# A change to a kernel

A Trainium2 kernel in Tile for eight cores. Each change is traced through the code before it is run; then its result is given, and at the end why.

## The inputs

From the reference program:

~~~python
kernel_name = 'mk_perceiver_d1_seqx_r4_56fbec'
~~~

The reference program's inputs, by name, type and shape, before any split over the cores:

~~~text
x: bfloat16 [128, 32, 256]
ctx_1024: bfloat16 [128, 257, 256]
L0_xattn_Wq: bfloat16 [256, 256]
L0_xattn_bq: bfloat16 [256]
L0_xattn_Wk: bfloat16 [256, 256]
L0_xattn_bk: bfloat16 [256]
L0_xattn_Wv: bfloat16 [256, 256]
L0_xattn_bv: bfloat16 [256]
L0_xattn_Wo: bfloat16 [256, 256]
L0_xattn_bo: bfloat16 [256]
L0_attn_in_w: bfloat16 [512, 256]
L0_attn_in_b: bfloat16 [512]
L0_attn_conv_w: bfloat16 [512, 1, 3]
L0_attn_conv_b: bfloat16 [512]
L0_attn_x_proj_w: bfloat16 [80, 512]
L0_attn_x_proj_b: bfloat16 [80]
L0_attn_dt_w: bfloat16 [512, 64]
L0_attn_dt_b: bfloat16 [512]
L0_attn_A_log: bfloat16 [512, 16]
L0_attn_D_param: bfloat16 [512]
L0_attn_out_w: bfloat16 [256, 512]
L0_attn_out_b: bfloat16 [256]
L0_ffn_w_gate: bfloat16 [1024, 256]
L0_ffn_w_up: bfloat16 [1024, 256]
L0_ffn_w_down: bfloat16 [256, 1024]
~~~

## The kernel

This version passes the check below.

~~~python
import concourse.bass as bass
from concourse import mybir
_BF = mybir.dt.bfloat16
_F16 = mybir.dt.float16
_F32 = mybir.dt.float32
_A = mybir.AluOpType
_F = mybir.ActivationFunctionType
_X = mybir.AxisListType.X
def input_shard_spec():
    ax = ("core_a", "core_b", "hbm")
    return {"x": (ax, None, None), "ctx_1024": (ax, None, None)}
def kernel(tc, ins, outs):
    nc = tc.nc
    x, ctx, out = ins["x"], ins["ctx_1024"], outs[0]
    V, S, G, T, D = nc.vector, nc.scalar, nc.gpsimd, nc.tensor, nc.sync
    NB, L, C = 16, 32, 256
    NT = 4
    with (
        tc.sbuf_pool(name="cst", bufs=1) as cp,
        tc.sbuf_pool(name="wk", bufs=2) as wp,
        tc.psum_pool(name="ps", bufs=2) as pp,
        tc.tile_pool(name="dr", bufs=1, space=bass.MemoryType.DRAM) as dp,
    ):
        pA_cm = tc.sbuf_pool(name="pA", bufs=1)
        pA = pA_cm.__enter__()
        def sa(shape, dt, name):
            return pA.tile(shape, dt, name=name)
        def sb(shape, dt, name):
            return cp.tile(shape, dt, name=name)
        def pbank(name="mm", bufs=5):
            return pp.tile([128, 512], _F32, name=name, tag=name, bufs=bufs)
        def ptr(name="tp", dt=_BF, bufs=3):
            return pp.tile([128, 1024], dt, name=name, tag="tp", bufs=bufs)
        def ldw(eng, name, key, pat, shape, mk=sa, **kw):
            t = mk(shape, _BF, name)
            eng.dma_start(out=t[:], in_=ins[key].rearrange(pat, **kw))
            return t
        ms = tc.manual_schedule()
        ms.__enter__()
        x_sb = sa([128, NT, C], _BF, "x_sb")
        xv = x.rearrange("b (t l) c -> l b t c", t=NT)
        for l in range(8):
            (S if l in (0, 3, 6) else D if l in (1, 4, 7) else G).dma_start(out=x_sb[l * 16:(l + 1) * 16, :, :], in_=xv[l])
        ident = sb([128, 128], _BF, "ident")
        G.memset(ident[:], 1.0)
        G.affine_select(out=ident[:], in_=ident[:], pattern=[[-1, 128]], compare_op=_A.is_equal,
                        fill=0.0, base=0, channel_multiplier=1)
        half = sb([128, 4], _F32, "half")
        G.memset(half[:], -0.5)
        wq = ldw(S, "wq", "L0_xattn_Wq", "(k p) c -> p k c", [128, 2, C], p=128)
        wk = ldw(S, "wkk", "L0_xattn_Wk", "(k p) c -> p k c", [128, 2, C], p=128)
        ctx_sb = sa([128, NB, 2, C], _BF, "ctx_sb")
        for g in range(4):
            D.dma_start(out=ctx_sb[:, g * 4:(g + 1) * 4],
                        in_=ctx[g * 4:(g + 1) * 4, 0:256, :].rearrange("b (p j) c -> p b j c", j=2))
        ctl = sa([16, C], _BF, "ctl")
        sm = sb([128, 104], _BF, "sm")
        with nc.allow_non_contiguous_dma(reason="small bias columns"):
            G.dma_start(out=sm[:, 92:94], in_=ins["L0_xattn_bq"].rearrange("(k p) -> p k", p=128))
        G.dma_start(out=ctl[:], in_=ctx[:, 256, :])
        G.dma_start(out=sm[:, 0:64], in_=ins["L0_attn_A_log"].rearrange("(p k) n -> p (k n)", k=4))
        G.dma_start(out=sm[:, 64:76], in_=ins["L0_attn_conv_w"].rearrange("(p k) o w -> p (k o w)", k=4))
        wo = ldw(D, "wo", "L0_xattn_Wo", "(k p) c -> p k c", [128, 2, C], p=128)
        wv = ldw(D, "wv", "L0_xattn_Wv", "(k p) c -> p k c", [128, 2, C], p=128)
        inw = ldw(D, "inw", "L0_attn_in_w", "(p k) c -> p k c", [128, 4, C], k=4)
        xpw = ldw(D, "xpw", "L0_attn_x_proj_w", "a b -> a b", [80, 512])
        dtw = ldw(D, "dtw", "L0_attn_dt_w", "(p k) c -> p k c", [128, 4, 64], k=4)
        outw = ldw(D, "outw", "L0_attn_out_w", "(k p) d -> p k d", [128, 2, 512], p=128)
        wg = ldw(D, "wg", "L0_ffn_w_gate", "(p k) c -> p k c", [128, 8, C], mk=sb, k=8)
        wu = ldw(D, "wu", "L0_ffn_w_up", "(p k) c -> p k c", [128, 8, C], mk=sb, k=8)
        wd = ldw(D, "wd", "L0_ffn_w_down", "(k p) i -> p k i", [128, 2, 1024], mk=sb, p=128)
        def ln_bn(src):
            st = wp.tile([128, 6], _F32, name="st", tag="st", bufs=4)
            V.bn_stats(st[:], src)
            return st
        def ln_stats(src, k, mvt):
            V.bn_aggr(mvt[:, k, :], ln_bn(src)[:])
        def ln_rstd(mvt, rs, a, b):
            V.tensor_scalar(rs[:, a:b], mvt[:, a:b, 1], 1e-5, None, _A.add)
            G.tensor_tensor(rs[:, a:b], rs[:, a:b], half[:, a:b], _A.pow)
        xnT = sa([128, 2, 512], _BF, "xnT")
        mva = sa([128, NT, 2], _F32, "mva")
        rsa = sa([128, NT], _F32, "rsa")
        ctl128 = sa([128, C], _BF, "ctl128")
        V.memset(ctl128[:], 0.0)
        sts = [ln_bn(x_sb[:, t, :]) for t in range(NT)]
        for t in range(NT):
            V.bn_aggr(mva[:, t, :], sts[t][:])
        ln_rstd(mva, rsa, 0, NT)
        q = G
        q.dma_start(out=sm[:, 76:80], in_=ins["L0_attn_in_b"].rearrange("(p k) -> p k", k=4))
        q.dma_start(out=sm[:, 80:84], in_=ins["L0_attn_conv_b"].rearrange("(p k) -> p k", k=4))
        q.dma_start(out=sm[:, 84:88], in_=ins["L0_attn_dt_b"].rearrange("(p k) -> p k", k=4))
        q.dma_start(out=sm[:, 88:92], in_=ins["L0_attn_D_param"].rearrange("(p k) -> p k", k=4))
        with nc.allow_non_contiguous_dma(reason="small bias columns"):
            q.dma_start(out=sm[:, 94:96], in_=ins["L0_xattn_bv"].rearrange("(k p) -> p k", p=128))
            q.dma_start(out=sm[0:80, 96:97], in_=ins["L0_attn_x_proj_b"].rearrange("(p o) -> p o", o=1))
        ctlb = sa([128, 4, C], _BF, "ctlb")
        for b in range(4):
            G.dma_start(out=ctlb[b * 32:(b + 1) * 32, :, :],
                        in_=ctx.rearrange("(g b) s c -> b s g c", b=4)[b, 256:257].broadcast_to([32, 4, C]))
        bob = sa([128, C], _BF, "bob")
        q.dma_start(out=bob[:], in_=ins["L0_xattn_bo"].rearrange("(o c) -> o c", o=1).broadcast_to([128, C]))
        oub = sb([128, C], _BF, "oub")
        q.dma_start(out=oub[:], in_=ins["L0_attn_out_b"].rearrange("(o c) -> o c", o=1).broadcast_to([128, C]))
        identh = sb([128, 128], _F16, "identh")
        G.tensor_copy(identh[:], ident[:])
        onesf = sb([128, 128], _F32, "onesf")
        G.memset(onesf[:], 1.0)
        hp = sa([128, 4, 34 * 16], _BF, "hp")
        for h in range(4):
            G.memset(hp[:, h, 0:16], 0.0)
            G.memset(hp[:, h, 33 * 16:34 * 16], 0.0)
        dtT = sb([80, 4, 128], _BF, "dtT")
        G.memset(dtT[:], 0.0)
        neg192 = sb([128, 1], _F32, "neg192")
        G.memset(neg192[:], -192.0)
        neg1536 = sb([128, 1], _F32, "neg1536")
        G.memset(neg1536[:], -1536.0)
        def w4(dst, pt):
            return dst
        m1 = sa([128, 2, C], _BF, "m1")
        ps = pbank()
        for k in range(2):
            for o in range(2):
                T.matmul(ps[:, k * 256:(k + 1) * 256], wq[:, o, k * 128:(k + 1) * 128], wk[:, o, :],
                         start=(o == 0), stop=(o == 1))
        S.activation(m1[:].rearrange("p k c -> p (k c)"), ps[:], _F.Copy, scale=1.0 / 16.0)
        ctT = sa([128, 2, NB, 258], _BF, "ctT")
        def ctx_tr(b2, eng):
            pt = ptr()
            ptv = pt[:].rearrange("p (k b j t) -> p k b j t", k=2, b=2, j=2)
            for k in range(2):
                for b in range(2):
                    for j in range(2):
                        T.transpose(ptv[:, k, b, j, :], ctx_sb[:, b2 * 2 + b, j, k * 128:(k + 1) * 128], ident[:])
            pt4 = pt[:].rearrange("p (k b s) -> p k b s", k=2, b=2)
            if eng is V:
                V.tensor_copy(ctT[:, :, b2 * 2:b2 * 2 + 2, 0:256], pt4)
            else:
                S.activation(ctT[:, :, b2 * 2:b2 * 2 + 2, 0:256], pt4, _F.Copy)
        ctx_tr(0, S)
        ctx_tr(1, S)
        pt = ptr()
        ptv = pt[:].rearrange("p (k t) -> p k t", k=2)
        for t in range(NT):
            xn = pA.tile([128, C], _BF, name="xn", tag="xn", bufs=4)
            V.tensor_scalar(xn[:], x_sb[:, t, :], mva[:, t, 0:1], rsa[:, t:t + 1], _A.subtract, _A.mult)
            for k in range(2):
                T.transpose(ptv[:, k, t * 128:(t + 1) * 128], xn[:, k * 128:(k + 1) * 128], ident[:])
        V.tensor_copy(xnT[:, 0, :], pt[:, 0:512])
        S.activation(xnT[:, 1, :], pt[:, 512:1024], _F.Copy)
        qb = sb([128, 2], _F32, "qb")
        ps = pbank()
        for k in range(2):
            for o in range(2):
                T.matmul(ps[:, k:k + 1], wk[:, o, k * 128:(k + 1) * 128], sm[:, 92 + o:93 + o],
                         start=(o == 0), stop=(o == 1))
        V.tensor_scalar(qb[:], ps[:, 0:2], 1.0 / 16.0, None, _A.mult)
        ctx_tr(2, V)
        qT = sa([128, 2, 512], _BF, "qT")
        for k in range(2):
            ps = pbank()
            for c in range(2):
                T.matmul(ps[:], m1[:, c, k * 128:(k + 1) * 128], xnT[:, c, :], start=(c == 0), stop=(c == 1))
            if k == 0:
                S.activation(qT[:, k, :], ps[:], _F.Identity, bias=qb[:, k:k + 1])
            else:
                V.tensor_scalar(qT[:, k, :], ps[:], qb[:, k:k + 1], None, _A.add)
        ctx_tr(3, S)
        V.tensor_copy(ctl128[0:16, :], ctl[:])
        pt = ptr()
        for k in range(2):
            T.transpose(pt[:, k * 128:(k + 1) * 128], ctl128[:, k * 128:(k + 1) * 128], ident[:])
        for k in range(2):
            V.tensor_copy(ctT[:, k, :, 256], pt[:, k * 128:k * 128 + 16])
        sf = sb([128, 104], _F32, "sf")
        V.tensor_copy(sf[:, 0:96], sm[:, 0:96])
        V.tensor_copy(sf[0:80, 96:97], sm[0:80, 96:97])
        negA = sb([128, 64], _F32, "negA")
        S.activation(negA[:], sf[:, 0:64], _F.Exp)
        G.tensor_scalar(negA[:], negA[:], -1.0, 0.0, _A.mult, _A.add)
        xb = sa([128, NT, C], _F32, "xb")
        for t in range(NT):
            G.tensor_tensor(xb[:, t, :], x_sb[:, t, :], bob[:], _A.add)
        diag = sb([128, 12, 128], _BF, "diag")
        diagA = sb([128, 64, 128], _BF, "diagA")
        for k in range(4):
            for w in range(3):
                G.tensor_scalar(diag[:, k * 3 + w, :], ident[:], sf[:, 64 + k * 3 + w:65 + k * 3 + w], 1.0, _A.mult, _A.mult)
        attT = sa([128, 2, 512], _BF, "attT")
        P, sr, PT, at, lt = [], [], [], [], []
        for g in range(4):
            ps = pbank()
            for b in range(4):
                for k in range(2):
                    T.matmul(ps[b * 32:(b + 1) * 32, 0:257],
                             qT[:, k, :].rearrange("p (l b) -> p b l", b=16)[:, g * 4 + b, :],
                             ctT[:, k, g * 4 + b, 0:257], start=(k == 0), stop=(k == 1),
                             tile_position=(0, b * 32))
            if g < 2:
                ctx_tr(g * 2 + 4, V)
                ctx_tr(g * 2 + 5, S)
            nm = sa([128, 1], _F32, "nm%d" % g)
            V.tensor_reduce(nm[:], ps[:, 0:257], _X, _A.max, negate=True)
            P.append(sa([128, 258], _BF, "P%d" % g))
            sr.append(sa([128, 2], _F32, "sr%d" % g))
            S.activation(P[g][:, 0:257], ps[:, 0:257], _F.Exp, bias=nm[:], accum_out=sr[g][:, 0:1])
        woT = sa([128, 2, C], _BF, "woT")
        wovT = sa([128, 2, C], _BF, "wovT")
        bvb = sa([128, 2, 128], _BF, "bvb")
        def pt_stage(g):
            pt = ptr()
            for j in range(2):
                T.transpose(pt[:, j * 128:(j + 1) * 128], P[g][:, j * 128:(j + 1) * 128], ident[:])
            PT.append(pA.tile([128, 2, 128], _BF, name="PT", tag="PT", bufs=4))
            V.tensor_copy(PT[g][:].rearrange("p j t -> p (j t)"), pt[:, 0:256])
            V.tensor_copy(sr[g][:, 1:2], P[g][:, 256:257])
            V.reciprocal(sr[g][:, 0:1], sr[g][:, 0:1])
            V.tensor_tensor(sr[g][:, 1:2], sr[g][:, 1:2], sr[g][:, 0:1], _A.mult)
            lt.append(pA.tile([128, C], _BF, name="lt", tag="lt", bufs=4))
            G.tensor_scalar(lt[g][:], ctlb[:, g, :], sr[g][:, 1:2], 1.0, _A.mult, _A.mult)
        def av_stage(g):
            ps2 = pbank()
            for b in range(4):
                for j in range(2):
                    T.matmul(ps2[b * 32:(b + 1) * 32, 0:256], PT[g][:, j, b * 32:(b + 1) * 32],
                             ctx_sb[:, g * 4 + b, j, :], start=(j == 0), stop=(j == 1),
                             tile_position=(0, b * 32))
            at.append(pA.tile([128, C], _BF, name="at", tag="at", bufs=4))
            V.scalar_tensor_tensor(at[g][:], ps2[:, 0:256], sr[g][:, 0:1], lt[g][:], _A.mult, _A.add)
        def at_stage(g):
            pt = ptr()
            for k in range(2):
                T.transpose(pt[:, k * 128:(k + 1) * 128], at[g][:, k * 128:(k + 1) * 128], ident[:])
            S.activation(attT[:].rearrange("p k (l b) -> p k b l", b=16)[:, :, g * 4:(g + 1) * 4, :],
                         pt[:, 0:256].rearrange("p (k b l) -> p k b l", k=2, b=4), _F.Copy)
        pt_stage(0)
        pt_stage(1)
        pt_stage(2)
        av_stage(0)
        pt_stage(3)
        av_stage(1)
        at_stage(0)
        av_stage(2)
        at_stage(1)
        av_stage(3)
        pt = ptr()
        for m in range(2):
            for o in range(2):
                T.transpose(pt[:, m * 256 + o * 128:m * 256 + (o + 1) * 128], wo[:, o, m * 128:(m + 1) * 128], ident[:])
        S.activation(woT[:].rearrange("p k c -> p (k c)"), pt[:, 0:512], _F.Copy)
        for m in range(2):
            V.tensor_copy(bvb[:, m, :], sm[:, 94 + m:95 + m].broadcast_to([128, 128]))
        at_stage(2)
        at_stage(3)
        ps = pbank()
        for c in range(2):
            for m in range(2):
                T.matmul(ps[:, c * 256:(c + 1) * 256], wv[:, m, c * 128:(c + 1) * 128], woT[:, m, :],
                         start=(m == 0), stop=(m == 1))
        S.activation(wovT[:].rearrange("p k c -> p (k c)"), ps[:], _F.Copy)
        def mkdiagA(a, b, eng):
            for k in range(a, b):
                if eng is S:
                    S.activation(diagA[:, k, :], ident[:], _F.Copy, scale=negA[:, k:k + 1])
                else:
                    eng.tensor_scalar(diagA[:, k, :], ident[:], negA[:, k:k + 1], 1.0, _A.mult, _A.mult)
        x1 = sb([128, NT, C], _F32, "x1")
        xn1T = sa([128, 2, 512], _BF, "xn1T")
        mvb = sa([128, NT, 2], _F32, "mvb")
        rsb = sa([128, NT], _F32, "rsb")
        for t in range(NT):
            ps = pbank()
            tl = slice(t * 128, (t + 1) * 128)
            for k in range(2):
                T.matmul(ps[:, 0:256], xnT[:, k, tl], woT[:, k, :], start=(k == 0), stop=False)
            for k in range(2):
                T.matmul(ps[:, 0:256], bvb[:, k, :], woT[:, k, :], start=False, stop=False)
            for k in range(2):
                T.matmul(ps[:, 0:256], attT[:, k, tl], wovT[:, k, :], start=False, stop=(k == 1))
            V.tensor_tensor(x1[:, t, :], ps[:, 0:256], xb[:, t, :], _A.add)
            if t:
                sts[t - 1] = ln_bn(x1[:, t - 1, :])
            if t > 1:
                V.bn_aggr(mvb[:, t - 2, :], sts[t - 2][:])
            if t == 3:
                ln_rstd(mvb, rsb, 0, 2)
        sts[3] = ln_bn(x1[:, 3, :])
        V.bn_aggr(mvb[:, 2, :], sts[2][:])
        V.bn_aggr(mvb[:, 3, :], sts[3][:])
        ln_rstd(mvb, rsb, 2, 4)
        inwT = sa([128, 2, 4, 128], _BF, "inwT")
        pt = ptr()
        ptv = pt[:].rearrange("p (k h d) -> p k h d", k=2, h=4)
        for k in range(2):
            for h in range(4):
                T.transpose(ptv[:, k, h, :], inw[:, h, k * 128:(k + 1) * 128], ident[:])
        S.activation(inwT[:].rearrange("p k h d -> p (k h d)"), pt[:], _F.Copy)
        mkdiagA(16, 48, G)
        asum = sb([128, 8], _F32, "asum")
        ws = sb([128, 8], _F32, "ws")
        wgT = sb([128, 2, 1024], _BF, "wgT")
        wuT = sb([128, 2, 1024], _BF, "wuT")
        wdT = sb([128, 8, C], _BF, "wdT")
        owT = sb([128, 4, C], _BF, "owT")
        def q_abs(i):
            jnk = wp.tile([128, 1024], _BF, name="jnk", tag="gs")
            wf = (wg, wu, wd)[i][:].rearrange("p k c -> p (k c)")
            for k in range(2):
                S.activation(jnk[:], wf[:, k * 1024:(k + 1) * 1024], _F.Abs, accum_out=asum[:, k * 3 + i:k * 3 + i + 1])
        def q_scale():
            ps = pbank()
            for k in range(2):
                T.matmul(ps[:, 0:3], onesf[:], asum[:, k * 3:k * 3 + 3], start=(k == 0), stop=(k == 1))
            V.tensor_scalar(ws[:, 0:3], ps[:, 0:3], 1.0 / 262144.0, 1e-5, _A.mult, _A.max)
            V.reciprocal(ws[:, 3:6], ws[:, 0:3])
            V.tensor_scalar(ws[:, 0:3], ws[:, 0:3], 1.0 / 127.0, None, _A.mult)
        def q_round(i, eng):
            tb = (wg, wu, wd)[i][:].rearrange("p k c -> p (k c)")
            eng.tensor_scalar(tb, tb, ws[:, 3 + i:4 + i], 192.0, _A.mult, _A.add)
            V.tensor_scalar(tb, tb, 193.0, 191.0, _A.min, _A.max)
        def q_tr(i, c, eng):
            tb = (wg, wu, wd)[i][:].rearrange("p k c -> p (k c)")
            pt = ptr()
            if i < 2:
                dst = (wgT, wuT)[i][:, c, :]
                for k in range(8):
                    T.transpose(pt[:, k * 128:(k + 1) * 128], tb[:, k * 256 + c * 128:k * 256 + (c + 1) * 128], ident[:])
            else:
                tbv = tb.rearrange("p (o i k) -> p o k i", o=2, k=8)
                dst = wdT[:, c * 4:(c + 1) * 4, :].rearrange("p k c -> p (k c)")
                for k in range(4):
                    for o in range(2):
                        T.transpose(pt[:, k * 256 + o * 128:k * 256 + (o + 1) * 128], tbv[:, o, c * 4 + k, :], ident[:])
            if eng is V:
                V.tensor_scalar(dst, pt[:], -192.0, None, _A.add)
            else:
                S.activation(dst, pt[:], _F.Identity, bias=neg192[:])
        for i in range(3):
            q_abs(i)
        xpT = sb([128, 4, 80], _BF, "xpT")
        pt = ptr()
        for h in range(4):
            T.transpose(pt[:, h * 128:h * 128 + 80],
                        xpw[:].rearrange("a (p k) -> a k p", k=4)[:, h, :], ident[0:80, 0:80])
        V.tensor_copy(xpT[:], pt[:, 0:512].rearrange("p (h a) -> p h a", h=4)[:, :, 0:80])
        pt = ptr()
        for h in range(4):
            T.transpose(pt[0:64, h * 128:(h + 1) * 128], dtw[:, h, :], ident[:])
        V.tensor_copy(dtT[0:64].rearrange("p h d -> p (h d)"), pt[0:64, 0:512])
        pt = ptr()
        for h in range(4):
            for o in range(2):
                T.transpose(pt[:, h * 256 + o * 128:h * 256 + (o + 1) * 128],
                            outw[:, o, :].rearrange("a (p k) -> a k p", k=4)[:, h, :], ident[:])
        S.activation(owT[:].rearrange("p h c -> p (h c)"), pt[:], _F.Copy)
        pt1 = ptr()
        ptv = pt1[:].rearrange("p (k t) -> p k t", k=2)
        for t in range(NT):
            xn = pA.tile([128, C], _BF, name="xn1", tag="xn", bufs=4)
            V.tensor_scalar(xn[:], x1[:, t, :], mvb[:, t, 0:1], rsb[:, t:t + 1], _A.subtract, _A.mult)
            for k in range(2):
                T.transpose(ptv[:, k, t * 128:(t + 1) * 128], xn[:, k * 128:(k + 1) * 128], ident[:])
        V.tensor_copy(xn1T[:, 0, :], pt1[:, 0:512])
        S.activation(xn1T[:, 1, :], pt1[:, 512:1024], _F.Copy)
        uT = sb([128, 4, 512], _BF, "uT")
        def inproj(h):
            ps = pbank()
            for k in range(2):
                T.matmul(ps[:], inwT[:, k, h, :], xn1T[:, k, :], start=(k == 0), stop=(k == 1))
            if h % 2:
                V.tensor_scalar(hp[:, h, 16:16 + 512], ps[:], sf[:, 76 + h:77 + h], None, _A.add)
            else:
                S.activation(hp[:, h, 16:16 + 512], ps[:], _F.Identity, bias=sf[:, 76 + h:77 + h])
        def conv(h):
            ps = pbank()
            for w in range(3):
                T.matmul(ps[:], diag[:, h * 3 + w, :], hp[:, h, w * 16:w * 16 + 512], start=(w == 0), stop=(w == 2))
            S.activation(uT[:, h, :], ps[:], _F.Silu, bias=sf[:, 80 + h:81 + h])
        inproj(0)
        inproj(1)
        inproj(2)
        conv(0)
        inproj(3)
        conv(1)
        conv(2)
        conv(3)
        q_scale()
        q_round(0, V)
        q_round(1, V)
        xd = sb([80, 512], _BF, "xd")
        ps = pbank()
        for h in range(4):
            T.matmul(ps[0:80, :], xpT[:, h, :], uT[:, h, :], start=(h == 0), stop=(h == 3))
        V.tensor_scalar(xd[:], ps[0:80, :], sf[0:80, 96:97], None, _A.add)
        Bd = dp.tile([512, 16], _BF, name="Bd")
        Bdv = Bd[:].rearrange("(l n) b -> n l b", n=16)
        D.dma_start(out=Bdv, in_=xd[64:80, :].rearrange("n (l b) -> n l b", b=16))
        Bbc = sb([128, L * 256], _BF, "Bbc")
        for i in range(4):
            D.dma_start(out=Bbc[:, i * 2048:(i + 1) * 2048],
                        in_=Bd[i * 128:(i + 1) * 128, :].rearrange("(o a) b -> o (a b)", o=1).broadcast_to([128, 2048]))
        de = sb([128, 4, 512], _BF, "de")
        du = sb([128, 4, 512], _BF, "du")
        uD = sb([128, 4, 512], _BF, "uD")
        for h in range(4):
            ps = pbank()
            T.matmul(ps[:], dtT[:, h, :], xd[:], start=True, stop=True)
            S.activation(de[:, h, :], ps[:], _F.Softplus, bias=sf[:, 84 + h:85 + h])
            V.tensor_tensor(du[:, h, :], de[:, h, :], uT[:, h, :], _A.mult)
        mkdiagA(48, 64, G)
        mkdiagA(0, 16, V)
        q_tr(0, 0, V)
        q_tr(0, 1, V)
        q_tr(1, 0, V)
        q_tr(1, 1, V)
        for h in range(4):
            G.tensor_scalar(uD[:, h, :], uT[:, h, :], sf[:, 88 + h:89 + h], 1.0, _A.mult, _A.mult)
        for t in range(NT):
            G.tensor_tensor(x1[:, t, :], x1[:, t, :], oub[:], _A.add)
        pA_cm.__exit__(None, None, None)
        pB_cm = tc.sbuf_pool(name="pB", bufs=1, reuse_waits="tile")
        pB = pB_cm.__enter__()
        dq = [pB.tile([128, 8, 4, 16, 16], _F16, name="dA%d" % t, tag="dA", bufs=2) for t in range(NT)]
        cq = [pB.tile([128, 8, 4, 16, 16], _BF, name="cc%d" % t, tag="cc", bufs=3) for t in range(NT)]
        mine = [sb([128, C], _BF, "mine%d" % t) for t in range(NT)]
        mvc = sb([128, NT, 2], _F32, "mvc")
        rsc = sb([128, NT], _F32, "rsc")
        def exps(t):
            for h in range(4):
                for ng in range(4):
                    ps = pbank()
                    for n in range(4):
                        T.matmul(ps[:, n * 128:(n + 1) * 128], diagA[:, h * 16 + ng * 4 + n, :],
                                 de[:, h, t * 128:(t + 1) * 128], start=True, stop=True)
                    S.activation(dq[t][:, :, h, ng * 4:(ng + 1) * 4, :].rearrange("p l n b -> p n l b"),
                                 ps[:].rearrange("p (n l b) -> p n l b", n=4, l=8), _F.Exp)
        def dbu(eng, l):
            eng.tensor_tensor(
                cq[l // 8][:, l % 8],
                Bbc[:, l * 256:(l + 1) * 256].rearrange("p (o n b) -> p o n b", o=1, n=16).broadcast_to([128, 4, 16, 16]),
                du[:].rearrange("p h (l o b) -> p h l o b", o=1, b=16)[:, :, l].broadcast_to([128, 4, 16, 16]), _A.mult)
        def step(l):
            t, p = l // 8, l - 1
            tms = []
            for k in range(2):
                tm = wp.tile([128, 2, 16, 16], _BF, name="tm%d" % k, tag="tm%d" % k, bufs=2)
                V.tensor_tensor(tm[:], dq[t][:, l % 8, k * 2:k * 2 + 2], cq[p // 8][:, p % 8, k * 2:k * 2 + 2], _A.mult)
                tms.append(tm)
            for k in range(2):
                V.tensor_tensor(cq[t][:, l % 8, k * 2:k * 2 + 2], cq[t][:, l % 8, k * 2:k * 2 + 2], tms[k][:], _A.add)
        nps = {}
        def nsum(t, q):
            if q == 0:
                nps[t] = pbank()
            o = nps[t][:, q * 128:(q + 1) * 128]
            T.matmul(o, ident[:], uD[:].rearrange("p h (l b) -> p h l b", b=16)[:, :, t * 8 + q * 2:t * 8 + q * 2 + 2, :],
                     start=True, stop=False)
            for n in range(16):
                T.matmul(o, ident[:], cq[t][:, q * 2:q * 2 + 2, :, n, :].rearrange("p l h b -> p h l b"),
                         start=False, stop=(n == 15))
        def ffn(t):
            ps = nps[t]
            yT = wp.tile([128, 4, 128], _BF, name="yT", tag="yT")
            S.activation(yT[:].rearrange("p h (q m) -> p h q m", q=4), ps[:].rearrange("p (q h m) -> p h q m", q=4, h=4), _F.Copy)
            ps = pbank()
            for h in range(4):
                T.matmul(ps[:, 0:256], yT[:, h, :], owT[:, h, :], start=(h == 0), stop=(h == 3))
            yield 0
            x2 = wp.tile([128, C], _F32, name="x2", tag="x2", bufs=4)
            V.tensor_tensor(x2[:], ps[:, 0:256], x1[:, t, :], _A.add)
            ln_stats(x2[:], t, mvc)
            V.tensor_scalar(rsc[:, t:t + 1], mvc[:, t, 1:2], 1e-5, None, _A.add)
            G.tensor_tensor(rsc[:, t:t + 1], rsc[:, t:t + 1], half[:, 0:1], _A.pow)
            xn = wp.tile([128, C], _F32, name="xn2", tag="xn2")
            V.tensor_scalar(xn[:], x2[:], mvc[:, t, 0:1], None, _A.subtract)
            am = wp.tile([128, 4], _F32, name="am", tag="am")
            V.tensor_reduce(am[:, 0:1], xn[:], _X, _A.max, apply_absolute_value=True)
            yield 1
            V.tensor_scalar(am[:, 0:1], am[:, 0:1], rsc[:, t:t + 1], 1e-5, _A.mult, _A.max)
            V.reciprocal(am[:, 1:2], am[:, 0:1])
            V.tensor_scalar(am[:, 1:2], am[:, 1:2], rsc[:, t:t + 1], 127.0, _A.mult, _A.mult)
            xq = wp.tile([128, C], _F16, name="xq", tag="xq")
            V.tensor_scalar(xq[:], xn[:], am[:, 1:2], 1536.0, _A.mult, _A.add)
            sg = wp.tile([128, 2], _F32, name="sg", tag="sg")
            V.tensor_scalar(sg[:], ws[:, 0:2], am[:, 0:1], None, _A.mult)
            pt = ptr(dt=_F16)
            for k in range(2):
                T.transpose(pt[:, k * 128:(k + 1) * 128], xq[:, k * 128:(k + 1) * 128], identh[:])
            yield 2
            xqT = wp.tile([128, 2, 128], _BF, name="xqT", tag="xqT")
            V.tensor_scalar(xqT[:].rearrange("p k t -> p (k t)"), pt[:, 0:256], -1536.0, None, _A.add)
            gs = wp.tile([128, 1024], _BF, name="gs", tag="gs")
            hr = wp.tile([128, 1024], _BF, name="hr", tag="hr")
            pu = []
            for i in range(2):
                ps = pbank()
                for k in range(2):
                    T.matmul(ps[:], xqT[:, k, :], wgT[:, k, i * 512:(i + 1) * 512], start=(k == 0), stop=(k == 1))
                S.activation(gs[:, i * 512:(i + 1) * 512], ps[:], _F.Silu, scale=sg[:, 0:1])
                ps = pbank()
                pu.append(ps)
                for k in range(2):
                    T.matmul(ps[:], xqT[:, k, :], wuT[:, k, i * 512:(i + 1) * 512], start=(k == 0), stop=(k == 1))
            yield 3
            ah = wp.tile([128, 4], _F32, name="ah", tag="ah")
            for i in range(2):
                V.tensor_tensor(hr[:, i * 512:(i + 1) * 512], pu[i][:], gs[:, i * 512:(i + 1) * 512], _A.mult)
                V.tensor_reduce(ah[:, i:i + 1], hr[:, i * 512:(i + 1) * 512], _X, _A.max, apply_absolute_value=True)
            yield 4
            V.tensor_scalar(ah[:, 0:1], ah[:, 0:1], ah[:, 1:2], sg[:, 1:2], _A.max, _A.mult)
            V.tensor_scalar(ah[:, 0:1], ah[:, 0:1], 1e-5, None, _A.max)
            V.reciprocal(ah[:, 1:2], ah[:, 0:1])
            V.tensor_scalar(ah[:, 1:2], ah[:, 1:2], sg[:, 1:2], 127.0, _A.mult, _A.mult)
            hq = wp.tile([128, 1024], _F16, name="hq", tag="hq")
            V.tensor_scalar(hq[:], hr[:], ah[:, 1:2], 1536.0, _A.mult, _A.add)
            V.tensor_scalar(ah[:, 2:3], ah[:, 0:1], ws[:, 2:3], None, _A.mult)
            hqT = wp.tile([128, 8, 128], _BF, name="hqT", tag="hqT")
            hqv = hq[:].rearrange("p (k i) -> p k i", k=8)
            pts = []
            for j in range(2):
                pt = ptr(dt=_F16)
                pts.append(pt)
                for k in range(4):
                    T.transpose(pt[:, k * 128:(k + 1) * 128], hqv[:, j * 4 + k, :], identh[:])
            yield 5
            hd = hqT[:].rearrange("p k t -> p (k t)")
            S.activation(hd[:, 512:1024], pts[1][:, 0:512], _F.Identity, bias=neg1536[:])
            V.tensor_scalar(hd[:, 0:512], pts[0][:, 0:512], -1536.0, None, _A.add)
            ps = pbank()
            for k in range(8):
                T.matmul(ps[:, 0:256], hqT[:, k, :], wdT[:, k, :], start=(k == 0), stop=(k == 7))
            yield 6
            V.scalar_tensor_tensor(mine[t][:], ps[:, 0:256], ah[:, 2:3], x2[:], _A.mult, _A.add)
            yield 7
        exps(0)
        for l in range(12):
            dbu(V, l)
        for t in range(1, 2):
            exps(t)
        q_round(2, V)
        q_tr(2, 0, S)
        q_tr(2, 1, S)
        ld = 12
        offs = (4, 5, 6, 9, 10, 11, 13)
        fs = {}
        for l in range(1, L):
            step(l)
            while ld < min(L, 12 + int(l * 0.9)):
                dbu(G, ld)
                ld += 1
            if l % 2 == 1:
                nsum(l // 8, (l % 8) // 2)
            if l % 8 == 7:
                t = l // 8
                fs[t] = ffn(t)
                next(fs[t])
                if t + 2 < NT:
                    exps(t + 2)
            for t in range(NT - 1):
                e = l - (t * 8 + 7)
                if e in offs:
                    next(fs[t])
        for e in range(25, 45):
            for t in range(NT):
                if t < NT - 1 and 31 - (t * 8 + 7) >= 99:
                    continue
                k = L - 1 + (e - 24) - (t * 8 + 7)
                if k in offs:
                    next(fs[t])
        ms.__exit__(None, None, None)
        every = [dp.tile([8, 16, 8, C], _BF, name="ev%d" % t) for t in range(NT)]
        ov = out.rearrange("b (t l) c -> b t (l c)", t=NT)
        with tc.collective(replica_groups=[list(range(8))], shared_outs=[e[:] for e in every], sems=NT) as cc_:
            inc = [cc_.remote_dma_broadcast_einops(every[t][:], mine[t][:], remote_sem=cc_.sems[t], repeat="R (l b) f -> S R b l f", sizes={"b": 16})
                   for t in range(NT)]
            for t in range(NT):
                cc_.wait_inc(cc_.sems[t], inc[t], acquire=[every[t][:]])
        for t in range(NT):
            D.dma_start(out=ov[:, t], in_=every[t][:].rearrange("r b l c -> (r b) (l c)"))
        pB_cm.__exit__(None, None, None)
~~~

## The check

Each version is built for the chip and then run in the instruction-level simulator with its race detector on. The run must end, and the outputs must be finite and agree with the reference within bounds. A version can fail by a data race, a semaphore race, a deadlock, NaN or inf, wrong values, a read of memory that it has not written, or a refusal by the build. The simulator fills memory that was never written with NaN and refuses most reads of bytes that still belong to an earlier tile. Tile gives a tile its slot at its first write; tiles of one tag take their slots in the order in which the code first writes them, while other ready work may be reordered; a deadlock over slots is found when the kernel is built.

## Change 1, to the kernel above

~~~diff
--- before.py
+++ after.py
@@ -65,7 +65,7 @@
         inw = ldw(D, "inw", "L0_attn_in_w", "(p k) c -> p k c", [128, 4, C], k=4)
         xpw = ldw(D, "xpw", "L0_attn_x_proj_w", "a b -> a b", [80, 512])
         dtw = ldw(D, "dtw", "L0_attn_dt_w", "(p k) c -> p k c", [128, 4, 64], k=4)
-        outw = ldw(D, "outw", "L0_attn_out_w", "(k p) d -> p k d", [128, 2, 512], p=128)
+        outw = ldw(D, "outw", "L0_attn_out_w", "(k p) d -> p k d", [128, 2, 512], mk=sb, p=128)
         wg = ldw(D, "wg", "L0_ffn_w_gate", "(p k) c -> p k c", [128, 8, C], mk=sb, k=8)
         wu = ldw(D, "wu", "L0_ffn_w_up", "(p k) c -> p k c", [128, 8, C], mk=sb, k=8)
         wd = ldw(D, "wd", "L0_ffn_w_down", "(k p) i -> p k i", [128, 2, 1024], mk=sb, p=128)
@@ -185,9 +185,6 @@
             G.tensor_tensor(xb[:, t, :], x_sb[:, t, :], bob[:], _A.add)
         diag = sb([128, 12, 128], _BF, "diag")
         diagA = sb([128, 64, 128], _BF, "diagA")
-        for k in range(4):
-            for w in range(3):
-                G.tensor_scalar(diag[:, k * 3 + w, :], ident[:], sf[:, 64 + k * 3 + w:65 + k * 3 + w], 1.0, _A.mult, _A.mult)
         attT = sa([128, 2, 512], _BF, "attT")
         P, sr, PT, at, lt = [], [], [], [], []
         for g in range(4):
@@ -235,69 +232,6 @@
                 T.transpose(pt[:, k * 128:(k + 1) * 128], at[g][:, k * 128:(k + 1) * 128], ident[:])
             S.activation(attT[:].rearrange("p k (l b) -> p k b l", b=16)[:, :, g * 4:(g + 1) * 4, :],
                          pt[:, 0:256].rearrange("p (k b l) -> p k b l", k=2, b=4), _F.Copy)
-        pt_stage(0)
-        pt_stage(1)
-        pt_stage(2)
-        av_stage(0)
-        pt_stage(3)
-        av_stage(1)
-        at_stage(0)
-        av_stage(2)
-        at_stage(1)
-        av_stage(3)
-        pt = ptr()
-        for m in range(2):
-            for o in range(2):
-                T.transpose(pt[:, m * 256 + o * 128:m * 256 + (o + 1) * 128], wo[:, o, m * 128:(m + 1) * 128], ident[:])
-        S.activation(woT[:].rearrange("p k c -> p (k c)"), pt[:, 0:512], _F.Copy)
-        for m in range(2):
-            V.tensor_copy(bvb[:, m, :], sm[:, 94 + m:95 + m].broadcast_to([128, 128]))
-        at_stage(2)
-        at_stage(3)
-        ps = pbank()
-        for c in range(2):
-            for m in range(2):
-                T.matmul(ps[:, c * 256:(c + 1) * 256], wv[:, m, c * 128:(c + 1) * 128], woT[:, m, :],
-                         start=(m == 0), stop=(m == 1))
-        S.activation(wovT[:].rearrange("p k c -> p (k c)"), ps[:], _F.Copy)
-        def mkdiagA(a, b, eng):
-            for k in range(a, b):
-                if eng is S:
-                    S.activation(diagA[:, k, :], ident[:], _F.Copy, scale=negA[:, k:k + 1])
-                else:
-                    eng.tensor_scalar(diagA[:, k, :], ident[:], negA[:, k:k + 1], 1.0, _A.mult, _A.mult)
-        x1 = sb([128, NT, C], _F32, "x1")
-        xn1T = sa([128, 2, 512], _BF, "xn1T")
-        mvb = sa([128, NT, 2], _F32, "mvb")
-        rsb = sa([128, NT], _F32, "rsb")
-        for t in range(NT):
-            ps = pbank()
-            tl = slice(t * 128, (t + 1) * 128)
-            for k in range(2):
-                T.matmul(ps[:, 0:256], xnT[:, k, tl], woT[:, k, :], start=(k == 0), stop=False)
-            for k in range(2):
-                T.matmul(ps[:, 0:256], bvb[:, k, :], woT[:, k, :], start=False, stop=False)
-            for k in range(2):
-                T.matmul(ps[:, 0:256], attT[:, k, tl], wovT[:, k, :], start=False, stop=(k == 1))
-            V.tensor_tensor(x1[:, t, :], ps[:, 0:256], xb[:, t, :], _A.add)
-            if t:
-                sts[t - 1] = ln_bn(x1[:, t - 1, :])
-            if t > 1:
-                V.bn_aggr(mvb[:, t - 2, :], sts[t - 2][:])
-            if t == 3:
-                ln_rstd(mvb, rsb, 0, 2)
-        sts[3] = ln_bn(x1[:, 3, :])
-        V.bn_aggr(mvb[:, 2, :], sts[2][:])
-        V.bn_aggr(mvb[:, 3, :], sts[3][:])
-        ln_rstd(mvb, rsb, 2, 4)
-        inwT = sa([128, 2, 4, 128], _BF, "inwT")
-        pt = ptr()
-        ptv = pt[:].rearrange("p (k h d) -> p k h d", k=2, h=4)
-        for k in range(2):
-            for h in range(4):
-                T.transpose(ptv[:, k, h, :], inw[:, h, k * 128:(k + 1) * 128], ident[:])
-        S.activation(inwT[:].rearrange("p k h d -> p (k h d)"), pt[:], _F.Copy)
-        mkdiagA(16, 48, G)
         asum = sb([128, 8], _F32, "asum")
         ws = sb([128, 8], _F32, "ws")
         wgT = sb([128, 2, 1024], _BF, "wgT")
@@ -337,8 +271,77 @@
                 V.tensor_scalar(dst, pt[:], -192.0, None, _A.add)
             else:
                 S.activation(dst, pt[:], _F.Identity, bias=neg192[:])
-        for i in range(3):
-            q_abs(i)
+        def mkdiagA(a, b, eng):
+            for k in range(a, b):
+                if eng is S:
+                    S.activation(diagA[:, k, :], ident[:], _F.Copy, scale=negA[:, k:k + 1])
+                else:
+                    eng.tensor_scalar(diagA[:, k, :], ident[:], negA[:, k:k + 1], 1.0, _A.mult, _A.mult)
+        q_abs(0)
+        pt_stage(0)
+        pt_stage(1)
+        pt_stage(2)
+        av_stage(0)
+        pt_stage(3)
+        av_stage(1)
+        at_stage(0)
+        av_stage(2)
+        at_stage(1)
+        av_stage(3)
+        pt = ptr()
+        for m in range(2):
+            for o in range(2):
+                T.transpose(pt[:, m * 256 + o * 128:m * 256 + (o + 1) * 128], wo[:, o, m * 128:(m + 1) * 128], ident[:])
+        S.activation(woT[:].rearrange("p k c -> p (k c)"), pt[:, 0:512], _F.Copy)
+        for m in range(2):
+            V.tensor_copy(bvb[:, m, :], sm[:, 94 + m:95 + m].broadcast_to([128, 128]))
+        at_stage(2)
+        at_stage(3)
+        ps = pbank()
+        for c in range(2):
+            for m in range(2):
+                T.matmul(ps[:, c * 256:(c + 1) * 256], wv[:, m, c * 128:(c + 1) * 128], woT[:, m, :],
+                         start=(m == 0), stop=(m == 1))
+        S.activation(wovT[:].rearrange("p k c -> p (k c)"), ps[:], _F.Copy)
+        for k in range(4):
+            for w in range(3):
+                G.tensor_scalar(diag[:, k * 3 + w, :], ident[:], sf[:, 64 + k * 3 + w:65 + k * 3 + w], 1.0, _A.mult, _A.mult)
+        q_abs(1)
+        q_abs(2)
+        mkdiagA(0, 20, G)
+        x1 = sb([128, NT, C], _F32, "x1")
+        xn1T = sa([128, 2, 512], _BF, "xn1T")
+        mvb = sa([128, NT, 2], _F32, "mvb")
+        rsb = sa([128, NT], _F32, "rsb")
+        for t in range(NT):
+            ps = pbank()
+            tl = slice(t * 128, (t + 1) * 128)
+            for k in range(2):
+                T.matmul(ps[:, 0:256], xnT[:, k, tl], woT[:, k, :], start=(k == 0), stop=False)
+            for k in range(2):
+                T.matmul(ps[:, 0:256], bvb[:, k, :], woT[:, k, :], start=False, stop=False)
+            for k in range(2):
+                T.matmul(ps[:, 0:256], attT[:, k, tl], wovT[:, k, :], start=False, stop=(k == 1))
+            V.tensor_tensor(x1[:, t, :], ps[:, 0:256], xb[:, t, :], _A.add)
+            if t:
+                sts[t - 1] = ln_bn(x1[:, t - 1, :])
+            if t > 1:
+                V.bn_aggr(mvb[:, t - 2, :], sts[t - 2][:])
+            if t == 3:
+                ln_rstd(mvb, rsb, 0, 2)
+        sts[3] = ln_bn(x1[:, 3, :])
+        V.bn_aggr(mvb[:, 2, :], sts[2][:])
+        V.bn_aggr(mvb[:, 3, :], sts[3][:])
+        ln_rstd(mvb, rsb, 2, 4)
+        inwT = sa([128, 2, 4, 128], _BF, "inwT")
+        pt = ptr()
+        ptv = pt[:].rearrange("p (k h d) -> p k h d", k=2, h=4)
+        for k in range(2):
+            for h in range(4):
+                T.transpose(ptv[:, k, h, :], inw[:, h, k * 128:(k + 1) * 128], ident[:])
+        S.activation(inwT[:].rearrange("p k h d -> p (k h d)"), pt[:], _F.Copy)
+        q_scale()
+        mkdiagA(20, 64, G)
         xpT = sb([128, 4, 80], _BF, "xpT")
         pt = ptr()
         for h in range(4):
@@ -349,12 +352,6 @@
         for h in range(4):
             T.transpose(pt[0:64, h * 128:(h + 1) * 128], dtw[:, h, :], ident[:])
         V.tensor_copy(dtT[0:64].rearrange("p h d -> p (h d)"), pt[0:64, 0:512])
-        pt = ptr()
-        for h in range(4):
-            for o in range(2):
-                T.transpose(pt[:, h * 256 + o * 128:h * 256 + (o + 1) * 128],
-                            outw[:, o, :].rearrange("a (p k) -> a k p", k=4)[:, h, :], ident[:])
-        S.activation(owT[:].rearrange("p h c -> p (h c)"), pt[:], _F.Copy)
         pt1 = ptr()
         ptv = pt1[:].rearrange("p (k t) -> p k t", k=2)
         for t in range(NT):
@@ -380,15 +377,14 @@
             S.activation(uT[:, h, :], ps[:], _F.Silu, bias=sf[:, 80 + h:81 + h])
         inproj(0)
         inproj(1)
+        q_round(0, V)
         inproj(2)
         conv(0)
         inproj(3)
+        q_round(1, V)
         conv(1)
         conv(2)
         conv(3)
-        q_scale()
-        q_round(0, V)
-        q_round(1, V)
         xd = sb([80, 512], _BF, "xd")
         ps = pbank()
         for h in range(4):
@@ -409,12 +405,6 @@
             T.matmul(ps[:], dtT[:, h, :], xd[:], start=True, stop=True)
             S.activation(de[:, h, :], ps[:], _F.Softplus, bias=sf[:, 84 + h:85 + h])
             V.tensor_tensor(du[:, h, :], de[:, h, :], uT[:, h, :], _A.mult)
-        mkdiagA(48, 64, G)
-        mkdiagA(0, 16, V)
-        q_tr(0, 0, V)
-        q_tr(0, 1, V)
-        q_tr(1, 0, V)
-        q_tr(1, 1, V)
         for h in range(4):
             G.tensor_scalar(uD[:, h, :], uT[:, h, :], sf[:, 88 + h:89 + h], 1.0, _A.mult, _A.mult)
         for t in range(NT):
@@ -535,19 +525,29 @@
             V.scalar_tensor_tensor(mine[t][:], ps[:, 0:256], ah[:, 2:3], x2[:], _A.mult, _A.add)
             yield 7
         exps(0)
-        for l in range(12):
+        for l in range(10):
             dbu(V, l)
+        q_tr(0, 0, V)
+        q_tr(0, 1, V)
+        q_tr(1, 0, V)
+        q_tr(1, 1, S)
+        pt = ptr()
+        for h in range(4):
+            for o in range(2):
+                T.transpose(pt[:, h * 256 + o * 128:h * 256 + (o + 1) * 128],
+                            outw[:, o, :].rearrange("a (p k) -> a k p", k=4)[:, h, :], ident[:])
+        S.activation(owT[:].rearrange("p h c -> p (h c)"), pt[:], _F.Copy)
         for t in range(1, 2):
             exps(t)
         q_round(2, V)
         q_tr(2, 0, S)
         q_tr(2, 1, S)
-        ld = 12
+        ld = 10
         offs = (4, 5, 6, 9, 10, 11, 13)
         fs = {}
         for l in range(1, L):
             step(l)
-            while ld < min(L, 12 + int(l * 0.9)):
+            while ld < min(L, 10 + int(l * 0.9)):
                 dbu(G, ld)
                 ld += 1
             if l % 2 == 1:
~~~

### Trace

1. The diff, in order.
 - `outw` gets `mk=sb`: it moves from pool `pA` to `cst`, 2·512·2 = 2048 B per partition.
 - The `diag` fill leaves its place before the attention loop.
 - The block from `pt_stage(0)` to `mkdiagA(16, 48, G)` goes below the `q_*` definitions. `mkdiagA` is defined ahead of it and `q_abs(0)` (S, tag `gs`) precedes it. `diag`, `q_abs(1)`, `q_abs(2)` and `mkdiagA(0, 20, G)` stand before the x1 loop; `q_scale()` (tag `mm`) and `mkdiagA(20, 64, G)` stand after `inwT`.
 - The `owT` transposes (tag `tp`) leave the place before `pt1`.
 - `q_round(0, V)` and `q_round(1, V)` go between the `inproj` and `conv` calls.
 - The old `mkdiagA` and `q_tr(0..1)` calls after `du` go.
 - The V `dbu` prefix is 10 instead of 12; then four `q_tr` calls (the last on S) and the `owT` block; `ld` starts at 10 and its bound is `10 + int(l * 0.9)`.

2. `outw` and the pool close. Does the late `owT` block read a tile of a closed pool? `pA_cm.__exit__` now precedes the transposes of `outw[:, o, :]`, and `pB` takes that space for `dA` and `cc`. In `pA` the bytes would have been handed over, but `mk=sb` puts the tile in `cp`, open to the end. Other operands of the late code, `wg`, `wu`, `wd`, `ident`, `neg192`, `ws`, `owT`, `wgT`, `wuT` and `wdT`, are all `sb`. No late read touches `pA`.

3. Space. `cst` before the change: 512 (`ident`, `half`, `sm`) + 12288 (`wg`, `wu`, `wd`) + 1280 (`oub`, `identh`, `onesf`) + 1024 (`dtT`) + 64 + 32 + 416 + 256 + 3072 (`diag`) + 16384 (`diagA`) + 4096 (`x1`) + 64 + 12288 (three transposed weights) + 2048 (`owT`) + 640 + 4096 (`uT`) + 1024 (`xd`) + 16384 (`Bbc`) + 12288 (`de`, `du`, `uD`) + 2048 (`mine`) + 64 = 90368 B. `wk` is about 31040 B. `pB` is 2·16384 + 3·16384 = 81920 B. The total is 203328, and 205376 with `outw`. The Trainium skill's SBUF page gives about 208 KiB usable, so about 7500 B remain. `pA`, near 79200 B without `outw`, stays below `pB`.

4. Quantization scales. Can `q_round` run before its scale or before the sum of absolute values? Program order is `q_abs(0)`, `q_abs(1)`, `q_abs(2)`, `q_scale()`, `q_round(0, V)`, `q_round(1, V)`. The accumulators fill columns k·3+i: 0 and 3, 1 and 4, 2 and 5. `q_scale` reads 0:3 and 3:6, all six written. `ws[:, 3:6]` is written by the reciprocal before `q_round` reads `ws[:, 3 + i:4 + i]`. The in-place write of `wg` follows its S reads in the traced order, so Tile records the write-after-read. `q_round(2, V)` still precedes both `q_tr(2, ...)`.

5. Does `q_abs(0)` on S, before the attention output stages, stall them for ever? It waits for the `wg` load on queue D. The loads ahead of it there write fresh tiles and need no S result, so the load lands. `jnk` takes tag `gs`, two slots: three `jnk` tiles, all written only by S, are over before the first `gs`. This is delay only.

6. `diag` and `diagA`. The `diag` fill covers k = 0..3, w = 0..2, columns 64..75 of `sf`, written earlier by V. It still comes before `conv(0)`. Old ranges of `diagA` were 16:48, 48:64 and 0:16; new ones are 0:20 and 20:64. First trip k = 0, seam 19 then 20, last 63: no gap. The readers in `exps(0)` use index h·16+ng·4+n, from 0 to 63, after all of them. GpSimd reads and writes only SBUF here, so its lack of PSUM access is not touched.

7. Queue cycles around the x1 loop. G now runs 20 diagonals before `ln_rstd(mvb, ...)`. Those need only `ident` and `negA`. The T matmul of `q_scale` needs `asum` from S; S has issued `q_abs(2)` before `inwT`'s copy and needs nothing from later V work. The sixth `mm` tile among `wovT`, four x1 banks and `q_scale` reuses the bank of `wovT`, copied by S already in order. No cycle forms.

8. `q_round` between the projections. V order is `inproj(1)`, `q_round(0)`, `inproj(3)`, `q_round(1)`. Each rounding needs only `ws` and the weight tile. `mm` banks of `inproj(2)` and `conv(0)` are released by S, those of `inproj(3)` by V. Nothing T owes V waits on a later V instruction.

9. Late `tp` tiles, three slots. In T order: `q_tr(0,0)`, `(0,1)`, `(1,0)`, `(1,1)`, `owT`, `(2,0)`, `(2,1)`. The fourth needs the first, which V copies after its ten `dbu` calls. Can those block? They need `Bbc`, from `xd` through `Bd` on D, and the `cc` slots, whose earlier owners in `pA` are all read by code above. None depends on the fourth tile. S order is `exps(0)`, `q_tr(1,1)`, `owT`, `exps(1)`, the same as T's, so no inversion exists. Each `pt[:]` read has 8·128 = 1024 columns written.

10. Is `q_tr(1, 1, S)` legal and equal? It reads bf16 PSUM on ScalarE with bias `neg192` (memset on G earlier) and writes bf16 SBUF. Values 191..193 minus 192 are exact in fp32 and in bf16. `wgT`, `wuT` and `owT` are complete before `ffn(0)`, at l = 7.

11. The `dbu` counter. Is any `cq` row read before being written? `step(l)` needs rows up to l; before it, ld = 10 + int((l-1)·0.9). At l = 1: 10. At l = 2: 10, and then row 10 is written. At l = 16: 10 + 13 = 23. At l = 31: capped at 32. Each exceeds l. The first write of `cq[3]`, row 24, comes at l = 17 (10 + 15 = 25), reusing the slot of `cq[0]`, whose last reads are `nsum(0, 3)` at l = 7 and `step(8)`. The slot is free without waiting on later work. Row 16 (`cq[2]`) comes at l = 8, since 10 + 7 = 17.

12. Weighing. The riskiest new access is the transpose of `outw` after `pA` is closed; `mk=sb` closes it. The counters, ranges, slot orders and space all hold, with only the byte margin resting on an estimate of padding. The forecast is that the version passes.

Verdict before the run: it passes the check (chance of passing: 92 in 100).

### Result

The version passed the check.

## Why change 1 passed

A near version deadlocked:

~~~text
concourse.bass_interp.DeadlockException: Deadlock detected!
Tile mm_848 (needed by I-849, InstMatmult from kernel.py::425) is waiting for a slot of tag 'mm' (without tag= or offset=, a tile's tag is its name) of pool 'ps' (bufs=5); all of that tag's slots are held by mm_818, mm_824, mm_830, mm_836, mm_842.
If the tiles on a line above must be live at the same time, raise bufs= for their tag or give some of them another tag.
Core 0, ins I-800, BassTilePoolBoundary (release boundary of pool pA) from kernel.py::412 deadlocked waiting for instruction I-965, InstMatmult from kernel.py::537 to complete in instruction I-800
[cut]
~~~

From that version to this one:

~~~diff
--- before.py
+++ after.py
@@ -66,5 +66,5 @@
         xpw = ldw(D, "xpw", "L0_attn_x_proj_w", "a b -> a b", [80, 512])
         dtw = ldw(D, "dtw", "L0_attn_dt_w", "(p k) c -> p k c", [128, 4, 64], k=4)
-        outw = ldw(D, "outw", "L0_attn_out_w", "(k p) d -> p k d", [128, 2, 512], p=128)
+        outw = ldw(D, "outw", "L0_attn_out_w", "(k p) d -> p k d", [128, 2, 512], mk=sb, p=128)
         wg = ldw(D, "wg", "L0_ffn_w_gate", "(p k) c -> p k c", [128, 8, C], mk=sb, k=8)
         wu = ldw(D, "wu", "L0_ffn_w_up", "(p k) c -> p k c", [128, 8, C], mk=sb, k=8)
~~~

The riskiest place is the `owT` block, which now transposes `outw` after `pA_cm.__exit__(None, None, None)`. The line that keeps it right is the load with `mk=sb`: it puts `outw` in `cst`, a pool that stays open to the end, so no late instruction reads a `pA` tile.

The near version differs only in that argument. There `outw` came from `sa`, hence `pA`. The message shows the result: I-800, the release boundary of pool `pA`, waits for I-965, an `InstMatmult` from line 537. Counted from the hunk header `+525,29`, that line is the `T.transpose` of `outw` in the late `owT` block. That instruction lies far behind the boundary in program order. What stands between includes `exps(0)`, whose five `mm` slots are all held while a sixth tile, mm_848, waits. The message does not print the whole cycle; likely the S activations that would free those slots write `dq[0]` in `pB`, over `pA` bytes, and so wait for the boundary, while the late transpose stands behind the stalled matmuls on the TensorE queue.

The rule comes from the message: a pool's release boundary waits for the readers of its tiles, even those traced after the exit.

On a chip. No chip run of this version is shown, and a pass in the simulator leaves that open.

The trace in hindsight. Step 2 decided it: `outw` is the only late operand that came from `pA`, and `mk=sb` moves it. Its picture of the prevented failure, "the bytes would have been handed over", is false: in the near version the boundary waited for the late reader, and that version deadlocked.

Step 7's "The sixth `mm` tile among `wovT`, four x1 banks and `q_scale` reuses the bank of `wovT`" recounts correctly: 1 + 4 + 1 tiles on five slots.

The recounts of steps 3, 6 and 11 hold: `cst` comes to 90368 B, `pB` to 81920 B, the `diagA` ranges cover 0 to 63, and row 24 is first written at l = 17. The pass settles the doubts over space and slot order.

To carry over. When a change moves a read of a tile past the exit of its pool, check that the tile is allocated from a pool still open there; otherwise the release boundary waits for that late reader, and a cycle can form with work that needs the released space.
